# Deeper x/x2 staging, a re-timed layer-norm chain in the first row group, engine warm-ups, and one completion semaphore for adjacency tiles

A Trainium2 kernel in raw Bass, reviewed for correctness before it was run.

## The reference

~~~python
import numpy as np
import jax
import jax.numpy as jnp
def _softmax(x, axis=-1):
    return jax.nn.softmax(x, axis=axis)
def _gelu(x):
    return jax.nn.gelu(x, approximate=True)
def _silu(x):
    return jax.nn.silu(x)
def _sigmoid(x):
    return jax.nn.sigmoid(x)
def _layernorm(x, axis=-1, eps=1e-05):
    m = jnp.mean(x, axis=axis, keepdims=True)
    v = jnp.var(x, axis=axis, keepdims=True)
    return (x - m) / jnp.sqrt(v + eps)
def _scatter_add(tgt, idx, src, axis=0):
    return tgt.at[idx].add(src)
def _segment_sum(src, seg, n):
    return jax.ops.segment_sum(src, seg, n)
kernel_name = 'mk_adj_preln_d1_adj_r2_4c57ce'
def setup_inputs(seed: int=0):
    np.random.seed(seed)
    _w = jnp.asarray
    def _rec_inputs():
        import jax
        import jax.numpy as jnp
        _gk = jax.random.key(seed)
        x = -0.0005207 + 1.001 * jax.random.normal(jax.random.fold_in(_gk, 1), (4096, 128), jnp.float32)
        _a = jax.random.bernoulli(jax.random.fold_in(_gk, 2), 0.00390625, (4096, 4096))
        _a = jnp.logical_or(_a, jnp.eye(4096, dtype=bool))
        _af = _a.astype(jnp.float32)
        _af = _af * jax.random.uniform(jax.random.fold_in(_gk, 3), (4096, 4096), jnp.float32, 0.05, 1)
        adj = _af
        return (x, adj)
    x, adj = _rec_inputs()
    def _L0_gnn_setup():
        import jax, jax.numpy as jnp
        import numpy as np
        N = 4096
        D = 128
        L = 3
        def _cxin_conv(x, a, eps, W, b):
            ax = a @ x
            h = ax + (1.0 + eps[0]) * ax
            for i in range(L):
                h = jax.nn.relu(h @ W[i].T + b[i])
            return h
        key = jax.random.key(seed)
        ks = jax.random.split(key, 8)
        s = 1.0 / np.sqrt(D)
        return {'x1': jax.random.normal(ks[0], (N, D), jnp.float32), 'x2': jax.random.normal(ks[1], (N, D), jnp.float32), 'G1': jax.random.uniform(ks[2], (N, N), jnp.float32), 'G2': jax.random.uniform(ks[3], (N, N), jnp.float32), 'eps1': jnp.zeros((1,), jnp.float32), 'eps2': jnp.zeros((1,), jnp.float32), 'W1': jax.random.normal(ks[4], (L, D, D), jnp.float32) * s, 'b1': jnp.zeros((L, D), jnp.float32), 'W2': jax.random.normal(ks[5], (L, D, D), jnp.float32) * s, 'b2': jnp.zeros((L, D), jnp.float32), 'Wm': jax.random.normal(ks[6], (D, 2 * D), jnp.float32) * (1.0 / np.sqrt(2 * D)), 'bm': jnp.zeros((D,), jnp.float32)}
    _L0_gnn_all = _L0_gnn_setup()
    _L0_gnn_in = {k: v for k, v in _L0_gnn_all.items() if k in ('x2', 'eps1', 'eps2', 'W1', 'b1', 'W2', 'b2', 'Wm', 'bm')}
    del _L0_gnn_all
    return {'x': x, 'adj': adj, 'L0_gnn_x2': _L0_gnn_in['x2'], 'L0_gnn_eps1': _L0_gnn_in['eps1'], 'L0_gnn_eps2': _L0_gnn_in['eps2'], 'L0_gnn_W1': _L0_gnn_in['W1'], 'L0_gnn_b1': _L0_gnn_in['b1'], 'L0_gnn_W2': _L0_gnn_in['W2'], 'L0_gnn_b2': _L0_gnn_in['b2'], 'L0_gnn_Wm': _L0_gnn_in['Wm'], 'L0_gnn_bm': _L0_gnn_in['bm']}
def reference(x, adj, L0_gnn_x2, L0_gnn_eps1, L0_gnn_eps2, L0_gnn_W1, L0_gnn_b1, L0_gnn_W2, L0_gnn_b2, L0_gnn_Wm, L0_gnn_bm):
    import jax
    import jax.numpy as jnp
    def _L0_gnn_ref(x1, x2, G1, G2, eps1, eps2, W1, b1, W2, b2, Wm, bm):
        import jax, jax.numpy as jnp
        import numpy as np
        N = 4096
        D = 128
        L = 3
        def _cxin_conv(x, a, eps, W, b):
            ax = a @ x
            h = ax + (1.0 + eps[0]) * ax
            for i in range(L):
                h = jax.nn.relu(h @ W[i].T + b[i])
            return h
        out1 = _cxin_conv(x1, G1, eps1, W1, b1)
        out2 = _cxin_conv(x2, G2, eps2, W2, b2)
        merged = jnp.concatenate((out1, out2), axis=1)
        return merged @ Wm.T + bm
    h = jnp.maximum(_layernorm(x, axis=-1), 0.0)
    x = x + _L0_gnn_ref(h, L0_gnn_x2, adj, adj, L0_gnn_eps1, L0_gnn_eps2, L0_gnn_W1, L0_gnn_b1, L0_gnn_W2, L0_gnn_b2, L0_gnn_Wm, L0_gnn_bm)
    return x
_drawn_inputs = setup_inputs
def setup_inputs(seed=0):
    import zlib
    import numpy as np
    out = dict(_drawn_inputs(seed))
    spreads = {'L0_gnn_b1': (0.0, 0.301), 'L0_gnn_b2': (0.0, 0.302), 'L0_gnn_bm': (0.0, 0.1)}
    factors = {}
    for name, (base, spread) in spreads.items():
        noise = np.random.default_rng([zlib.crc32(name.encode()), seed]).standard_normal(out[name].shape)
        drawn = base * np.exp(spread * noise) if base else spread * noise
        out[name] = jnp.asarray(drawn.astype(out[name].dtype))
    for name, factor in factors.items():
        out[name] = (out[name] * factor).astype(out[name].dtype)
    return out
~~~

## The kernel before

This version passed the check below.

~~~python
from contextlib import ExitStack
import concourse.bass as bass
from concourse import mybir
F32 = mybir.dt.float32
F32R = mybir.dt.float32r
ALU = mybir.AluOpType
ACT = mybir.ActivationFunctionType
P = 128
ROWS = 512
KB_TILE = 4
RING = 4
STAGE = 2
LAYERS = 3
LN_EPS = 1e-5
POOL_FROM = 1
X2, H = 0, 1
def gnn_kernel(nc, adj_tiles, x, x2, x_t, weights_t, biases, eps, out_t):
    GROUPS, TILES = adj_tiles.shape[0], adj_tiles.shape[1]
    KBS = TILES * KB_TILE
    TILE_COLS = KB_TILE * ROWS
    CHUNK = KB_TILE * P
    MATS = 2 * LAYERS + 2
    PIECES = {0: KB_TILE, 1: 2}
    EARLY = [(t, p) for t, n in PIECES.items() for p in range(n - 1)]
    EVACS = 2 * (LAYERS + 1)
    assert x.shape == (P, KBS * P) and GROUPS * ROWS == x_t.shape[1] and TILES % RING == 0
    with ExitStack() as ctx:
        def sb(name, shape, dt=F32):
            return ctx.enter_context(nc.sbuf_tensor(name, shape, dt))
        def bank(name):
            return ctx.enter_context(nc.psum_tensor(name, [P, ROWS], F32))
        def sem(name):
            return ctx.enter_context(nc.semaphore(name))
        adj_raw = sb("adj_raw", [P, RING, TILE_COLS])
        adj_hi = sb("adj_hi", [P, RING, TILE_COLS], F32R)
        adj_lo = sb("adj_lo", [P, RING, TILE_COLS], F32R)
        feat_hi = sb("feat_hi", [P, 2, KBS * P], F32R)
        feat_lo = sb("feat_lo", [P, 2, KBS * P], F32R)
        x2_raw = sb("x2_raw", [P, STAGE, CHUNK])
        x_raw = sb("x_raw", [P, STAGE, CHUNK])
        x_norm = sb("x_norm", [P, CHUNK])
        stats = sb("stats", [P, KB_TILE, 6])
        mean_var = sb("mean_var", [P, KB_TILE, 2])
        variance = sb("variance", [P, KB_TILE])
        root = sb("root", [P, KB_TILE])
        root_inv = sb("root_inv", [P, KB_TILE])
        half_quot = sb("half_quot", [P, KB_TILE])
        std = sb("std", [P, KB_TILE])
        rstd = sb("rstd", [P, KB_TILE])
        w_raw = sb("w_raw", [P, MATS * P])
        w_hi = sb("w_hi", [P, MATS * P], F32R)
        w_lo = sb("w_lo", [P, MATS * P], F32R)
        bias = sb("bias", [P, 2 * LAYERS + 1])
        eps_sb = sb("eps_sb", [P, 2])
        agg_scale = sb("agg_scale", [P, 2])
        act_hi = sb("act_hi", [P, 2, ROWS], F32R)
        act_lo = sb("act_lo", [P, 2, ROWS], F32R)
        act_full = sb("act_full", [P, 2, ROWS])
        x_res = sb("x_res", [P, ROWS])
        y_sb = sb("y_sb", [P, ROWS])
        acc = [bank("acc_x2"), bank("acc_h")]
        layer_ps = [[bank(f"layer_ps{i}{b}") for b in (X2, H)] for i in range(2)]
        merge_ps = bank("merge_ps")
        adj_landed = [sem(f"adj_landed{s}") for s in range(RING)]
        early_landed = [sem(f"early_landed{n}") for n in range(len(EARLY))]
        x2_landed = [sem(f"x2_landed{s}") for s in range(STAGE)]
        x_landed = [sem(f"x_landed{s}") for s in range(STAGE)]
        w_landed = sem("w_landed")
        small_landed = sem("small_landed")
        adj_hi_done = sem("adj_hi_done")
        adj_lo_done = sem("adj_lo_done")
        early_hi_done = sem("early_hi_done")
        early_lo_done = sem("early_lo_done")
        tile_used = sem("tile_used")
        x2_hi_done = sem("x2_hi_done")
        x2_lo_done = sem("x2_lo_done")
        h_hi_done = sem("h_hi_done")
        h_lo_done = sem("h_lo_done")
        stats_done = sem("stats_done")
        moments_done = sem("moments_done")
        variance_done = sem("variance_done")
        root_done = sem("root_done")
        std_step = sem("std_step")
        norm_done = sem("norm_done")
        w_hi_done = sem("w_hi_done")
        w_lo_done = sem("w_lo_done")
        scale_part = sem("scale_part")
        scale_done = sem("scale_done")
        acc_done = [sem("acc_x2_done"), sem("acc_h_done")]
        layer_done = sem("layer_done")
        merge_done = sem("merge_done")
        act_hi_done = sem("act_hi_done")
        act_lo_done = sem("act_lo_done")
        act_full_done = sem("act_full_done")
        last_layer_done = [sem("last_layer_done_x2"), sem("last_layer_done_h")]
        last_full_done = sem("last_full_done")
        y_done = sem("y_done")
        res_in_y_out = sem("res_in_y_out")
        def mat(w, i):
            return w[:, i * P:(i + 1) * P]
        def layer_mat(i, b):
            return i if b == H else LAYERS + i
        def layer_bias(i, b):
            return bias[:, layer_mat(i, b):layer_mat(i, b) + 1]
        def chunk(feat, b, c):
            return feat[:, b, c * CHUNK:(c + 1) * CHUNK]
        def uses(g, t):
            return g * (TILES // RING) + t // RING + 1
        def pieces(t):
            n = PIECES.get(t, 1)
            return [(p * KB_TILE // n, KB_TILE // n, EARLY.index((t, p)) if p < n - 1 else None) for p in range(n)]
        block = ctx.enter_context(nc.Block())
        @block.sync
        def _(sp):
            def load_tile(g, t):
                sp.wait_ge(adj_lo_done, g * TILES + (t - RING + 1))
                sp.dma_start(adj_raw[:, t % RING, :], adj_tiles[g, t]).then_inc(adj_landed[t % RING], 16)
            def load_x2(c):
                if c >= STAGE:
                    sp.wait_ge(x2_hi_done, c - STAGE + 1)
                    sp.wait_ge(x2_lo_done, c - STAGE + 1)
                sp.dma_start(x2_raw[:, c % STAGE, :], x2[:, c * CHUNK:(c + 1) * CHUNK]).then_inc(x2_landed[c % STAGE], 16)
            def load_x(c):
                if c >= STAGE:
                    sp.wait_ge(norm_done, c - STAGE + 1)
                sp.dma_start(x_raw[:, c % STAGE, :], x[:, c * CHUNK:(c + 1) * CHUNK]).then_inc(x_landed[c % STAGE], 16)
            load_x2(0)
            for t in range(TILES):
                for k, n, early in pieces(t):
                    if t >= RING:
                        sp.wait_ge(adj_lo_done, t - RING + 1)
                    cols = slice(k * ROWS, (k + n) * ROWS)
                    sp.dma_start(adj_raw[:, t % RING, cols], adj_tiles[0, t, :, cols]).then_inc(
                        adj_landed[t % RING] if early is None else early_landed[early], 16)
                    if t == 0 and k == 0:
                        load_x(0)
                if t == 0:
                    load_x(1)
                    load_x2(1)
                elif t + 1 < TILES:
                    load_x2(t + 1)
                    load_x(t + 1)
            with sp.Fori(1, GROUPS) as g:
                for t in range(TILES):
                    load_tile(g, t)
        @block.gpsimd
        def _(pool):
            for c in range(POOL_FROM, TILES):
                pool.wait_ge(x2_landed[c % STAGE], 16 * (c // STAGE + 1))
                pool.wait_ge(x2_hi_done, c + 1)
                pool.tensor_tensor(chunk(feat_lo, X2, c), x2_raw[:, c % STAGE, :], chunk(feat_hi, X2, c),
                                   ALU.subtract).then_inc(x2_lo_done, 1)
        @block.scalar
        def _(act):
            def split_tile(g, t):
                act.wait_ge(adj_landed[t % RING], 16 * uses(g, t))
                act.wait_ge(tile_used, g * TILES + (t - RING + 1))
                act.activation(adj_hi[:, t % RING, :], adj_raw[:, t % RING, :], ACT.Copy).then_inc(adj_hi_done, 1)
            def split_piece(t, k, n, early):
                if early is None:
                    act.wait_ge(adj_landed[t % RING], 16 * uses(0, t))
                else:
                    act.wait_ge(early_landed[early], 16)
                if t >= RING:
                    act.wait_ge(tile_used, t - RING + 1)
                cols = slice(k * ROWS, (k + n) * ROWS)
                act.activation(adj_hi[:, t % RING, cols], adj_raw[:, t % RING, cols], ACT.Copy).then_inc(
                    adj_hi_done if early is None else early_hi_done, 1)
            def split_x2(c):
                act.wait_ge(x2_landed[c % STAGE], 16 * (c // STAGE + 1))
                act.activation(chunk(feat_hi, X2, c), x2_raw[:, c % STAGE, :], ACT.Copy).then_inc(x2_hi_done, 1)
            def root_of_variance(c):
                act.wait_ge(variance_done, c + 1)
                act.activation(root[:, :], variance[:, :], ACT.Sqrt).then_inc(root_done, 1)
            def split_h(c):
                act.wait_ge(norm_done, c + 1)
                act.activation(chunk(feat_hi, H, c), x_norm[:, :], ACT.Relu).then_inc(h_hi_done, 1)
            def take_aggregate(g, b):
                act.wait_ge(acc_done[b], g + 1)
                act.activation(act_full[:, b, :], acc[b][:, :], ACT.Copy,
                               scale=agg_scale[:, b:b + 1]).then_inc(act_full_done, 1)
            def take_layer(g, i, b):
                act.wait_ge(layer_done, g * (2 * LAYERS) + (2 * i + b + 1))
                act.activation(act_full[:, b, :], layer_ps[i % 2][b][:, :], ACT.Relu,
                               bias=layer_bias(i, b)).then_inc(act_full_done, 1)
            def rows(g):
                return bass.ds(g * ROWS, ROWS)
            def load_residual(g):
                act.dma_start(x_res[:, :], x_t[:, rows(g)]).then_inc(res_in_y_out, 16)
            def store(g):
                act.wait_ge(y_done, g + 1)
                act.dma_start(out_t[:, rows(g)], y_sb[:, :]).then_inc(res_in_y_out, 16)
            split_x2(0)
            for t in range(TILES):
                for n, piece in enumerate(pieces(t)):
                    split_piece(t, *piece)
                    if t == 0 and n == 0:
                        root_of_variance(0)
                if t == 0:
                    split_h(0)
                    split_x2(1)
                if t + 1 < TILES:
                    if t > 0:
                        split_x2(t + 1)
                    root_of_variance(t + 1)
                    split_h(t + 1)
                if t == 1:
                    act.dma_start(eps_sb[:, :], eps.to_broadcast([P, 2])).then_inc(small_landed, 16)
                    act.dma_start(bias[:, :], biases).then_inc(small_landed, 16)
                    act.dma_start(w_raw[:, :], weights_t).then_inc(w_landed, 16)
                    load_residual(0)
            act.wait_ge(w_landed, 16)
            act.activation(w_hi[:, :], w_raw[:, :], ACT.Copy).then_inc(w_hi_done, 1)
            act.wait_ge(small_landed, 32)
            act.wait_ge(scale_done, 2)
            with act.Fori(1, GROUPS) as g:
                for t in range(TILES):
                    split_tile(g, t)
                    if t == 1:
                        for b in (X2, H):
                            take_aggregate(g - 1, b)
                    if 3 <= t < 3 + LAYERS:
                        for b in (X2, H):
                            take_layer(g - 1, t - 3, b)
                store(g - 1)
                load_residual(g)
            take_aggregate(GROUPS - 1, X2)
            for i in range(LAYERS):
                act.wait_ge(last_layer_done[X2], i + 1)
                act.activation(act_full[:, X2, :], layer_ps[i % 2][X2][:, :], ACT.Relu,
                               bias=layer_bias(i, X2)).then_inc(act_full_done, 1)
            store(GROUPS - 1)
            act.wait_ge(res_in_y_out, 16 * 2 * GROUPS)
        @block.vector
        def _(dve):
            def split_tile(g, t):
                dve.wait_ge(adj_hi_done, g * TILES + (t + 1))
                dve.wait_ge(tile_used, g * TILES + (t - RING + 1))
                dve.tensor_tensor(adj_lo[:, t % RING, :], adj_raw[:, t % RING, :], adj_hi[:, t % RING, :],
                                  ALU.subtract).then_inc(adj_lo_done, 1)
            def split_activations(g, i):
                for b in (X2, H):
                    dve.wait_ge(act_full_done, g * EVACS + (2 * i + b + 1))
                    dve.tensor_copy(act_hi[:, b, :], act_full[:, b, :]).then_inc(act_hi_done, 1)
                    dve.wait_ge(act_hi_done, g * EVACS + (2 * i + b + 1))
                    dve.tensor_tensor(act_lo[:, b, :], act_full[:, b, :], act_hi[:, b, :],
                                      ALU.subtract).then_inc(act_lo_done, 1)
            def residual(g):
                dve.wait_ge(merge_done, g + 1)
                dve.wait_ge(res_in_y_out, 16 * (2 * g + 1))
                dve.scalar_tensor_tensor(out=y_sb[:, :], in0=merge_ps[:, :], scalar=bias[:, 2 * LAYERS:2 * LAYERS + 1],
                                         in1=x_res[:, :], op0=ALU.add, op1=ALU.add).then_inc(y_done, 1)
            def split_piece(t, k, n, early):
                if early is None:
                    dve.wait_ge(adj_hi_done, t + 1)
                else:
                    dve.wait_ge(early_hi_done, early + 1)
                if t >= RING:
                    dve.wait_ge(tile_used, t - RING + 1)
                cols = slice(k * ROWS, (k + n) * ROWS)
                dve.tensor_tensor(adj_lo[:, t % RING, cols], adj_raw[:, t % RING, cols], adj_hi[:, t % RING, cols],
                                  ALU.subtract).then_inc(adj_lo_done if early is None else early_lo_done, 1)
            def split_x2(c):
                dve.wait_ge(x2_hi_done, c + 1)
                dve.tensor_tensor(chunk(feat_lo, X2, c), x2_raw[:, c % STAGE, :], chunk(feat_hi, X2, c),
                                  ALU.subtract).then_inc(x2_lo_done, 1)
            def moments(c):
                dve.wait_ge(x_landed[c % STAGE], 16 * (c // STAGE + 1))
                for k in range(KB_TILE):
                    dve.bn_stats(stats[:, k, :], x_raw[:, c % STAGE, k * P:(k + 1) * P]).then_inc(stats_done, 1)
                for k in range(KB_TILE):
                    dve.wait_ge(stats_done, KB_TILE * c + k + 1)
                    dve.bn_aggr(mean_var[:, k, :], stats[:, k, :]).then_inc(moments_done, 1)
                dve.wait_ge(moments_done, KB_TILE * (c + 1))
                dve.tensor_scalar(variance[:, :], mean_var[:, :, 1], LN_EPS, None, ALU.add).then_inc(variance_done, 1)
            def normalise(c):
                dve.wait_ge(root_done, c + 1)
                dve.reciprocal(root_inv[:, :], root[:, :]).then_inc(std_step, 1)
                dve.wait_ge(std_step, 4 * c + 1)
                dve.scalar_tensor_tensor(out=half_quot[:, :], in0=variance[:, :], scalar=0.5, in1=root_inv[:, :],
                                         op0=ALU.mult, op1=ALU.mult).then_inc(std_step, 1)
                dve.wait_ge(std_step, 4 * c + 2)
                dve.scalar_tensor_tensor(out=std[:, :], in0=root[:, :], scalar=0.5, in1=half_quot[:, :],
                                         op0=ALU.mult, op1=ALU.add).then_inc(std_step, 1)
                dve.wait_ge(std_step, 4 * c + 3)
                dve.reciprocal(rstd[:, :], std[:, :]).then_inc(std_step, 1)
                dve.wait_ge(std_step, 4 * c + 4)
                for k in range(KB_TILE):
                    cols = slice(k * P, (k + 1) * P)
                    last = dve.tensor_scalar(x_norm[:, cols], x_raw[:, c % STAGE, cols], mean_var[:, k, 0:1],
                                             rstd[:, k:k + 1], ALU.subtract, ALU.mult)
                last.then_inc(norm_done, 1)
            def split_h(c):
                dve.wait_ge(norm_done, c + 1)
                dve.wait_ge(h_hi_done, c + 1)
                dve.scalar_tensor_tensor(out=chunk(feat_lo, H, c), in0=x_norm[:, :], scalar=0.0, in1=chunk(feat_hi, H, c),
                                         op0=ALU.max, op1=ALU.subtract).then_inc(h_lo_done, 1)
            split_x2(0)
            for t in range(TILES):
                for n, piece in enumerate(pieces(t)):
                    split_piece(t, *piece)
                    if t == 0 and n == 0:
                        moments(0)
                    if t == 0 and n == 1:
                        normalise(0)
                if t == 0:
                    split_h(0)
                if t + 1 < TILES:
                    if t + 1 < POOL_FROM:
                        split_x2(t + 1)
                    moments(t + 1)
                    normalise(t + 1)
                    split_h(t + 1)
            dve.wait_ge(w_hi_done, 1)
            dve.tensor_tensor(w_lo[:, :], w_raw[:, :], w_hi[:, :], ALU.subtract).then_inc(w_lo_done, 1)
            dve.wait_ge(small_landed, 32)
            for n, b in enumerate((H, X2)):
                dve.tensor_scalar(agg_scale[:, b:b + 1], eps_sb[:, n:n + 1], 1.0, 1.0, ALU.add,
                                  ALU.add).then_inc(scale_done, 1)
            with dve.Fori(1, GROUPS) as g:
                for t in range(TILES):
                    split_tile(g, t)
                    if t == 1:
                        split_activations(g - 1, 0)
                    if 3 <= t < 3 + LAYERS:
                        split_activations(g - 1, t - 2)
                    if t == 3 + LAYERS:
                        residual(g - 1)
            dve.wait_ge(acc_done[H], GROUPS)
            dve.tensor_scalar(act_full[:, H, :], acc[H][:, :], agg_scale[:, H:H + 1], None,
                              ALU.mult).then_inc(last_full_done, 1)
            for i in range(LAYERS):
                dve.wait_ge(last_layer_done[H], i + 1)
                dve.tensor_scalar(act_full[:, H, :], layer_ps[i % 2][H][:, :], layer_bias(i, H), 0.0,
                                  ALU.add, ALU.max).then_inc(last_full_done, 1)
            residual(GROUPS - 1)
        @block.tensor
        def _(pe):
            def add_blocks(b, t, k, n, lo_tile):
                for kb in range(t * KB_TILE + k, t * KB_TILE + k + n):
                    col = kb % KB_TILE * ROWS
                    rows = (adj_lo if lo_tile else adj_hi)[:, t % RING, col:col + ROWS]
                    for feat in (feat_hi,) if lo_tile else (feat_hi, feat_lo):
                        mm = pe.matmul(acc[b][:, :], feat[:, b, kb * P:(kb + 1) * P], rows,
                                       start=(kb == 0 and not lo_tile and feat is feat_hi),
                                       stop=(kb == KBS - 1 and lo_tile))
                return mm
            def aggregate_first(t):
                pe.wait_ge(x2_hi_done, t + 1)
                pe.wait_ge(x2_lo_done, t + 1)
                for k, n, early in pieces(t):
                    pe.wait_ge(*((adj_hi_done, t + 1) if early is None else (early_hi_done, early + 1)))
                    add_blocks(X2, t, k, n, False)
                    pe.wait_ge(*((adj_lo_done, t + 1) if early is None else (early_lo_done, early + 1)))
                    mm = add_blocks(X2, t, k, n, True)
                if t == TILES - 1:
                    mm.then_inc(acc_done[X2], 1)
                pe.wait_ge(h_hi_done, t + 1)
                pe.wait_ge(h_lo_done, t + 1)
                add_blocks(H, t, 0, KB_TILE, False)
                add_blocks(H, t, 0, KB_TILE, True).then_inc(acc_done[H] if t == TILES - 1 else tile_used, 1)
            def aggregate(g, t):
                pe.wait_ge(adj_hi_done, g * TILES + (t + 1))
                if t == 0:
                    pe.wait_ge(act_full_done, (g - 1) * EVACS + 1)
                add_blocks(X2, t, 0, KB_TILE, False)
                pe.wait_ge(adj_lo_done, g * TILES + (t + 1))
                mm = add_blocks(X2, t, 0, KB_TILE, True)
                if t == TILES - 1:
                    mm.then_inc(acc_done[X2], 1)
                if t == 0:
                    pe.wait_ge(act_full_done, (g - 1) * EVACS + 2)
                add_blocks(H, t, 0, KB_TILE, False)
                add_blocks(H, t, 0, KB_TILE, True).then_inc(acc_done[H] if t == TILES - 1 else tile_used, 1)
            def product(out, terms):
                parts = [(mat(w, i), a[:, b, :]) for w, a in ((w_hi, act_hi), (w_lo, act_hi), (w_hi, act_lo))
                         for i, b in terms]
                for n, (w, a) in enumerate(parts):
                    mm = pe.matmul(out[:, :], w, a, start=(n == 0), stop=(n == len(parts) - 1))
                return mm
            def layer(g, i):
                for b in (X2, H):
                    pe.wait_ge(act_lo_done, g * EVACS + (2 * i + b + 1))
                    product(layer_ps[i % 2][b], [(layer_mat(i, b), b)]).then_inc(layer_done, 1)
            def merge(g):
                pe.wait_ge(act_lo_done, g * EVACS + EVACS)
                product(merge_ps, [(2 * LAYERS + 1, X2), (2 * LAYERS, H)]).then_inc(merge_done, 1)
            for t in range(TILES):
                aggregate_first(t)
            pe.wait_ge(acc_done[H], 1)
            pe.nop().then_inc(tile_used, 1)
            pe.wait_ge(w_lo_done, 1)
            with pe.Fori(1, GROUPS) as g:
                for t in range(TILES):
                    aggregate(g, t)
                    if 1 <= t < 1 + LAYERS:
                        layer(g - 1, t - 1)
                    if t == 1 + LAYERS:
                        merge(g - 1)
                pe.wait_ge(acc_done[H], g + 1)
                pe.nop().then_inc(tile_used, 1)
            def last_operands_ready(i):
                return ((act_full_done, (GROUPS - 1) * EVACS + i + 1), (last_full_done, i + 1))
            for i in range(LAYERS):
                for b in (X2, H):
                    pe.wait_ge(*last_operands_ready(i)[b])
                    pe.matmul(layer_ps[i % 2][b][:, :], mat(w_raw, layer_mat(i, b)), act_full[:, b, :],
                              start=True, stop=True).then_inc(last_layer_done[b], 1)
            for b in (X2, H):
                pe.wait_ge(*last_operands_ready(LAYERS)[b])
                mm = pe.matmul(merge_ps[:, :], mat(w_raw, 2 * LAYERS + (b == X2)), act_full[:, b, :],
                               start=(b == X2), stop=(b == H))
            mm.then_inc(merge_done, 1)
def kernel(x, adj, L0_gnn_x2, L0_gnn_eps1, L0_gnn_eps2, L0_gnn_W1, L0_gnn_b1, L0_gnn_W2, L0_gnn_b2, L0_gnn_Wm,
           L0_gnn_bm):
    import numpy as np
    import concourse.bacc as bacc
    from concourse.bass_utils import run_bass_kernel_spmd
    x, adj, x2 = np.asarray(x), np.asarray(adj), np.asarray(L0_gnn_x2)
    n, d = x.shape
    groups, tiles = n // ROWS, n // (P * KB_TILE)
    adj_tiles = np.ascontiguousarray(
        adj.reshape(groups, ROWS, P, tiles, KB_TILE).transpose(0, 3, 2, 4, 1)).reshape(groups, tiles, P, KB_TILE * ROWS)
    w1, w2, wm = np.asarray(L0_gnn_W1), np.asarray(L0_gnn_W2), np.asarray(L0_gnn_Wm)
    weights_t = np.concatenate([w.T for w in w1] + [w.T for w in w2] + [wm[:, :d].T, wm[:, d:].T], axis=1)
    biases = np.concatenate([np.asarray(L0_gnn_b1).T, np.asarray(L0_gnn_b2).T, np.asarray(L0_gnn_bm)[:, None]], axis=1)
    eps = np.concatenate([np.asarray(L0_gnn_eps1), np.asarray(L0_gnn_eps2)])[None, :]
    arrays = {
        "adj_tiles": adj_tiles,
        "x": np.ascontiguousarray(x).reshape(P, -1),
        "x2": np.ascontiguousarray(x2).reshape(P, -1),
        "x_t": np.ascontiguousarray(x.T),
        "weights_t": np.ascontiguousarray(weights_t),
        "biases": np.ascontiguousarray(biases),
        "eps": np.ascontiguousarray(eps),
    }
    nc = bacc.Bacc("TRN2", target_bir_lowering=False, num_devices=1)
    args = [nc.dram_tensor(name, a.shape, mybir.dt.from_np(a.dtype), kind="ExternalInput").ap()
            for name, a in arrays.items()]
    args.append(nc.dram_tensor("y_t", (d, n), F32, kind="ExternalOutput").ap())
    gnn_kernel(nc, *args)
    r = run_bass_kernel_spmd(nc, [arrays], core_ids=[0])
    return np.ascontiguousarray(r.results[0]["y_t"].T)
~~~

## The change

The change shortens the first row group. The x and x2 chunks get four staging slots instead of two, the next chunk's `bn_stats` fill the gaps of the current chunk's standard-deviation chain, and `mean_var` is kept in two halves so that statistics can run one chunk ahead. Small dummy operations on GpSimd and ScalarE move first-use costs ahead of the real work. The last matmul of every tile now increments `tile_used` directly, so `acc_done[H]` and the TensorE wait-and-`nop` pair at each group end disappear.

~~~diff
--- before.py
+++ after.py
@@ -8,9 +8,9 @@
 P = 128
 ROWS = 512
 KB_TILE = 4
 RING = 4
-STAGE = 2
+STAGE = 4
 LAYERS = 3
 LN_EPS = 1e-5
 POOL_FROM = 1
 X2, H = 0, 1
@@ -39,9 +39,9 @@
         x2_raw = sb("x2_raw", [P, STAGE, CHUNK])
         x_raw = sb("x_raw", [P, STAGE, CHUNK])
         x_norm = sb("x_norm", [P, CHUNK])
         stats = sb("stats", [P, KB_TILE, 6])
-        mean_var = sb("mean_var", [P, KB_TILE, 2])
+        mean_var = sb("mean_var", [P, 2, KB_TILE, 2])
         variance = sb("variance", [P, KB_TILE])
         root = sb("root", [P, KB_TILE])
         root_inv = sb("root_inv", [P, KB_TILE])
         half_quot = sb("half_quot", [P, KB_TILE])
@@ -49,8 +49,10 @@
         rstd = sb("rstd", [P, KB_TILE])
         w_raw = sb("w_raw", [P, MATS * P])
         w_hi = sb("w_hi", [P, MATS * P], F32R)
         w_lo = sb("w_lo", [P, MATS * P], F32R)
+        pool_scratch = sb("pool_scratch", [P, 3])
+        act_scratch = sb("act_scratch", [P, 2])
         bias = sb("bias", [P, 2 * LAYERS + 1])
         eps_sb = sb("eps_sb", [P, 2])
         agg_scale = sb("agg_scale", [P, 2])
         act_hi = sb("act_hi", [P, 2, ROWS], F32R)
@@ -64,8 +66,10 @@
         adj_landed = [sem(f"adj_landed{s}") for s in range(RING)]
         early_landed = [sem(f"early_landed{n}") for n in range(len(EARLY))]
         x2_landed = [sem(f"x2_landed{s}") for s in range(STAGE)]
         x_landed = [sem(f"x_landed{s}") for s in range(STAGE)]
+        pool_scratch_set = sem("pool_scratch_set")
+        act_scratch_set = sem("act_scratch_set")
         w_landed = sem("w_landed")
         small_landed = sem("small_landed")
         adj_hi_done = sem("adj_hi_done")
         adj_lo_done = sem("adj_lo_done")
@@ -85,9 +89,9 @@
         w_hi_done = sem("w_hi_done")
         w_lo_done = sem("w_lo_done")
         scale_part = sem("scale_part")
         scale_done = sem("scale_done")
-        acc_done = [sem("acc_x2_done"), sem("acc_h_done")]
+        acc_x2_done = sem("acc_x2_done")
         layer_done = sem("layer_done")
         merge_done = sem("merge_done")
         act_hi_done = sem("act_hi_done")
         act_lo_done = sem("act_lo_done")
@@ -133,19 +137,19 @@
                     sp.dma_start(adj_raw[:, t % RING, cols], adj_tiles[0, t, :, cols]).then_inc(
                         adj_landed[t % RING] if early is None else early_landed[early], 16)
                     if t == 0 and k == 0:
                         load_x(0)
-                if t == 0:
-                    load_x(1)
-                    load_x2(1)
-                elif t + 1 < TILES:
+                if t + 1 < TILES:
                     load_x2(t + 1)
                     load_x(t + 1)
             with sp.Fori(1, GROUPS) as g:
                 for t in range(TILES):
                     load_tile(g, t)
         @block.gpsimd
         def _(pool):
+            pool.memset(pool_scratch[:, :], 0.0).then_inc(pool_scratch_set, 1)
+            pool.wait_ge(pool_scratch_set, 1)
+            pool.tensor_tensor(pool_scratch[:, 0:1], pool_scratch[:, 1:2], pool_scratch[:, 2:3], ALU.subtract)
             for c in range(POOL_FROM, TILES):
                 pool.wait_ge(x2_landed[c % STAGE], 16 * (c // STAGE + 1))
                 pool.wait_ge(x2_hi_done, c + 1)
                 pool.tensor_tensor(chunk(feat_lo, X2, c), x2_raw[:, c % STAGE, :], chunk(feat_hi, X2, c),
@@ -175,9 +179,12 @@
             def split_h(c):
                 act.wait_ge(norm_done, c + 1)
                 act.activation(chunk(feat_hi, H, c), x_norm[:, :], ACT.Relu).then_inc(h_hi_done, 1)
             def take_aggregate(g, b):
-                act.wait_ge(acc_done[b], g + 1)
+                if b == X2:
+                    act.wait_ge(acc_x2_done, g + 1)
+                else:
+                    act.wait_ge(tile_used, (g + 1) * TILES)
                 act.activation(act_full[:, b, :], acc[b][:, :], ACT.Copy,
                                scale=agg_scale[:, b:b + 1]).then_inc(act_full_done, 1)
             def take_layer(g, i, b):
                 act.wait_ge(layer_done, g * (2 * LAYERS) + (2 * i + b + 1))
@@ -189,22 +196,19 @@
                 act.dma_start(x_res[:, :], x_t[:, rows(g)]).then_inc(res_in_y_out, 16)
             def store(g):
                 act.wait_ge(y_done, g + 1)
                 act.dma_start(out_t[:, rows(g)], y_sb[:, :]).then_inc(res_in_y_out, 16)
-            split_x2(0)
+            act.wait_ge(act_scratch_set, 1)
+            act.activation(act_scratch[:, 0:1], act_scratch[:, 1:2], ACT.Sqrt)
             for t in range(TILES):
+                split_x2(t)
                 for n, piece in enumerate(pieces(t)):
                     split_piece(t, *piece)
                     if t == 0 and n == 0:
                         root_of_variance(0)
-                if t == 0:
-                    split_h(0)
-                    split_x2(1)
+                split_h(t)
                 if t + 1 < TILES:
-                    if t > 0:
-                        split_x2(t + 1)
                     root_of_variance(t + 1)
-                    split_h(t + 1)
                 if t == 1:
                     act.dma_start(eps_sb[:, :], eps.to_broadcast([P, 2])).then_inc(small_landed, 16)
                     act.dma_start(bias[:, :], biases).then_inc(small_landed, 16)
                     act.dma_start(w_raw[:, :], weights_t).then_inc(w_landed, 16)
@@ -263,55 +267,71 @@
             def split_x2(c):
                 dve.wait_ge(x2_hi_done, c + 1)
                 dve.tensor_tensor(chunk(feat_lo, X2, c), x2_raw[:, c % STAGE, :], chunk(feat_hi, X2, c),
                                   ALU.subtract).then_inc(x2_lo_done, 1)
-            def moments(c):
-                dve.wait_ge(x_landed[c % STAGE], 16 * (c // STAGE + 1))
-                for k in range(KB_TILE):
-                    dve.bn_stats(stats[:, k, :], x_raw[:, c % STAGE, k * P:(k + 1) * P]).then_inc(stats_done, 1)
+            def node_stats(c, k):
+                if k == 0:
+                    dve.wait_ge(x_landed[c % STAGE], 16 * (c // STAGE + 1))
+                dve.bn_stats(stats[:, k, :], x_raw[:, c % STAGE, k * P:(k + 1) * P]).then_inc(stats_done, 1)
+            def variances(c):
                 for k in range(KB_TILE):
                     dve.wait_ge(stats_done, KB_TILE * c + k + 1)
-                    dve.bn_aggr(mean_var[:, k, :], stats[:, k, :]).then_inc(moments_done, 1)
+                    dve.bn_aggr(mean_var[:, c % 2, k, :], stats[:, k, :]).then_inc(moments_done, 1)
                 dve.wait_ge(moments_done, KB_TILE * (c + 1))
-                dve.tensor_scalar(variance[:, :], mean_var[:, :, 1], LN_EPS, None, ALU.add).then_inc(variance_done, 1)
-            def normalise(c):
+                dve.tensor_scalar(variance[:, :], mean_var[:, c % 2, :, 1], LN_EPS, None, ALU.add).then_inc(variance_done, 1)
+            def normalise(c, next_stats):
+                def between(k):
+                    if next_stats:
+                        node_stats(c + 1, k)
                 dve.wait_ge(root_done, c + 1)
                 dve.reciprocal(root_inv[:, :], root[:, :]).then_inc(std_step, 1)
+                between(0)
                 dve.wait_ge(std_step, 4 * c + 1)
                 dve.scalar_tensor_tensor(out=half_quot[:, :], in0=variance[:, :], scalar=0.5, in1=root_inv[:, :],
                                          op0=ALU.mult, op1=ALU.mult).then_inc(std_step, 1)
+                between(1)
                 dve.wait_ge(std_step, 4 * c + 2)
                 dve.scalar_tensor_tensor(out=std[:, :], in0=root[:, :], scalar=0.5, in1=half_quot[:, :],
                                          op0=ALU.mult, op1=ALU.add).then_inc(std_step, 1)
+                between(2)
                 dve.wait_ge(std_step, 4 * c + 3)
                 dve.reciprocal(rstd[:, :], std[:, :]).then_inc(std_step, 1)
+                between(3)
                 dve.wait_ge(std_step, 4 * c + 4)
                 for k in range(KB_TILE):
                     cols = slice(k * P, (k + 1) * P)
-                    last = dve.tensor_scalar(x_norm[:, cols], x_raw[:, c % STAGE, cols], mean_var[:, k, 0:1],
+                    last = dve.tensor_scalar(x_norm[:, cols], x_raw[:, c % STAGE, cols], mean_var[:, c % 2, k, 0:1],
                                              rstd[:, k:k + 1], ALU.subtract, ALU.mult)
                 last.then_inc(norm_done, 1)
+                if next_stats:
+                    variances(c + 1)
             def split_h(c):
                 dve.wait_ge(norm_done, c + 1)
                 dve.wait_ge(h_hi_done, c + 1)
                 dve.scalar_tensor_tensor(out=chunk(feat_lo, H, c), in0=x_norm[:, :], scalar=0.0, in1=chunk(feat_hi, H, c),
                                          op0=ALU.max, op1=ALU.subtract).then_inc(h_lo_done, 1)
+            dve.memset(act_scratch[:, :], 1.0).then_inc(act_scratch_set, 1)
             split_x2(0)
-            for t in range(TILES):
-                for n, piece in enumerate(pieces(t)):
+            first, second, *rest = pieces(0)
+            split_piece(0, *first)
+            for k in range(KB_TILE):
+                node_stats(0, k)
+            variances(0)
+            split_piece(0, *second)
+            normalise(0, False)
+            for piece in rest:
+                split_piece(0, *piece)
+            split_h(0)
+            for k in range(KB_TILE):
+                node_stats(1, k)
+            variances(1)
+            for t in range(1, TILES):
+                if t < POOL_FROM:
+                    split_x2(t)
+                normalise(t, t + 1 < TILES)
+                for piece in pieces(t):
                     split_piece(t, *piece)
-                    if t == 0 and n == 0:
-                        moments(0)
-                    if t == 0 and n == 1:
-                        normalise(0)
-                if t == 0:
-                    split_h(0)
-                if t + 1 < TILES:
-                    if t + 1 < POOL_FROM:
-                        split_x2(t + 1)
-                    moments(t + 1)
-                    normalise(t + 1)
-                    split_h(t + 1)
+                split_h(t)
             dve.wait_ge(w_hi_done, 1)
             dve.tensor_tensor(w_lo[:, :], w_raw[:, :], w_hi[:, :], ALU.subtract).then_inc(w_lo_done, 1)
             dve.wait_ge(small_landed, 32)
             for n, b in enumerate((H, X2)):
@@ -325,9 +345,9 @@
                     if 3 <= t < 3 + LAYERS:
                         split_activations(g - 1, t - 2)
                     if t == 3 + LAYERS:
                         residual(g - 1)
-            dve.wait_ge(acc_done[H], GROUPS)
+            dve.wait_ge(tile_used, GROUPS * TILES)
             dve.tensor_scalar(act_full[:, H, :], acc[H][:, :], agg_scale[:, H:H + 1], None,
                               ALU.mult).then_inc(last_full_done, 1)
             for i in range(LAYERS):
                 dve.wait_ge(last_layer_done[H], i + 1)
@@ -353,26 +373,26 @@
                     add_blocks(X2, t, k, n, False)
                     pe.wait_ge(*((adj_lo_done, t + 1) if early is None else (early_lo_done, early + 1)))
                     mm = add_blocks(X2, t, k, n, True)
                 if t == TILES - 1:
-                    mm.then_inc(acc_done[X2], 1)
+                    mm.then_inc(acc_x2_done, 1)
                 pe.wait_ge(h_hi_done, t + 1)
                 pe.wait_ge(h_lo_done, t + 1)
                 add_blocks(H, t, 0, KB_TILE, False)
-                add_blocks(H, t, 0, KB_TILE, True).then_inc(acc_done[H] if t == TILES - 1 else tile_used, 1)
+                add_blocks(H, t, 0, KB_TILE, True).then_inc(tile_used, 1)
             def aggregate(g, t):
                 pe.wait_ge(adj_hi_done, g * TILES + (t + 1))
                 if t == 0:
                     pe.wait_ge(act_full_done, (g - 1) * EVACS + 1)
                 add_blocks(X2, t, 0, KB_TILE, False)
                 pe.wait_ge(adj_lo_done, g * TILES + (t + 1))
                 mm = add_blocks(X2, t, 0, KB_TILE, True)
                 if t == TILES - 1:
-                    mm.then_inc(acc_done[X2], 1)
+                    mm.then_inc(acc_x2_done, 1)
                 if t == 0:
                     pe.wait_ge(act_full_done, (g - 1) * EVACS + 2)
                 add_blocks(H, t, 0, KB_TILE, False)
-                add_blocks(H, t, 0, KB_TILE, True).then_inc(acc_done[H] if t == TILES - 1 else tile_used, 1)
+                add_blocks(H, t, 0, KB_TILE, True).then_inc(tile_used, 1)
             def product(out, terms):
                 parts = [(mat(w, i), a[:, b, :]) for w, a in ((w_hi, act_hi), (w_lo, act_hi), (w_hi, act_lo))
                          for i, b in terms]
                 for n, (w, a) in enumerate(parts):
@@ -386,20 +406,16 @@
                 pe.wait_ge(act_lo_done, g * EVACS + EVACS)
                 product(merge_ps, [(2 * LAYERS + 1, X2), (2 * LAYERS, H)]).then_inc(merge_done, 1)
             for t in range(TILES):
                 aggregate_first(t)
-            pe.wait_ge(acc_done[H], 1)
-            pe.nop().then_inc(tile_used, 1)
             pe.wait_ge(w_lo_done, 1)
             with pe.Fori(1, GROUPS) as g:
                 for t in range(TILES):
                     aggregate(g, t)
                     if 1 <= t < 1 + LAYERS:
                         layer(g - 1, t - 1)
                     if t == 1 + LAYERS:
                         merge(g - 1)
-                pe.wait_ge(acc_done[H], g + 1)
-                pe.nop().then_inc(tile_used, 1)
             def last_operands_ready(i):
                 return ((act_full_done, (GROUPS - 1) * EVACS + i + 1), (last_full_done, i + 1))
             for i in range(LAYERS):
                 for b in (X2, H):
~~~

## The check

The check is the build for the chip, then a run in the instruction-level simulator with its race detector on. The run must end, and the outputs must be finite and agree with the reference within bounds. The ways it can end:

A. it passes
B. a data race: two accesses to the same memory (SBUF, PSUM or DRAM) that nothing orders, a PSUM bank conflict among them
C. a semaphore race: a wait that different increments can meet, or an increment or clear that is not ordered with a wait and can change what the wait sees
D. deadlock or hang: instructions wait on each other for ever, whether the build finds the cycle, the simulator stops, or the run times out
E. NaN or inf turns up in an output or on the way
F. wrong values: finite, but they differ from the reference by more than the check allows
G. a read of memory that was never written or still holds another tile's data, or an access out of bounds
H. the build refuses the kernel: no space, an operand or instruction that the hardware rules do not allow, or a check of the builder such as low-precision accumulation
I. the chip stops the program with an error

## The review, before the run

**Space.** This is the tightest count.
- The three adjacency rings and two feature arrays take 5 × 32768 = 163840 bytes per partition.
- `x2_raw` and `x_raw` at `STAGE = 4` take 16384, `x_norm` 2048, and the weights 12288.
- The three `act_*` arrays take 12288, `x_res` and `y_sb` 4096, and the small tensors 320.
- The total is 211264. The Trainium skill's SBUF page gives about 208 KiB usable (212992).
- Padding all 13 small tensors to 128 bytes gives 212608, which still fits. PSUM stays at seven banks.

**tile_used.** Every tile's last H matmul increments it: 8 in group 0 and 8 in each of 7 trips, so 64.
- `dve.wait_ge(tile_used, GROUPS * TILES)` asks for 64.
- `take_aggregate(g - 1, H)` asks for 8g, which is the last H matmul of group g-1.
- TensorE is the only producer and increments in order.
- ScalarE reaches that wait after `split_tile(g, 1)`, which needs only 8g-2, so there is no cycle.
- `acc[H]` is rewritten only after `act_full_done` reaches (g-1)·8+2, as before.
- `acc_x2_done` gets one increment per group, eight in all.
- The removed wait and `nop` guarded nothing else. Ring slots are still freed by a matmul that follows every reader of the tile.

**x2_lo_done has two producers.** VectorE handles c=0 and GpSimd c≥1, so a wait for 1 must not be met by GpSimd.
- GpSimd's first increment needs `x2_hi_done` ≥ 2, from ScalarE's `split_x2(1)`.
- ScalarE reaches that after `split_h(0)`, which waits on `norm_done`. VectorE raises `norm_done` after its own `split_x2(0)`. The order holds.

**Staging reuse.**
- `load_x2(c)` waits for hi and lo counts of c-3, so both readers of chunk c-4 are done.
- `load_x(c)` waits `norm_done` ≥ c-3, after the last reader of that slot.
- The landed thresholds `16 * (c // STAGE + 1)` match two loads per slot. The second load cannot start before the first is consumed.

**Layer-norm chain on VectorE.** Chunk 0 and chunk 1 statistics are explicit. `normalise(1..6, True)` produces chunks 2..7, and `normalise(7, False)` ends the chain. This gives 32 `stats_done`, 32 `moments_done`, 8 `variance_done` and 32 `std_step`.
- `stats` is overwritten inside `normalise(c)`, after `variances(c)` waited for all four `bn_aggr`.
- `variance` and `root`: `variances(c + 1)` follows the `root_done` wait and the waits on both DVE readers. ScalarE rewrites `root` only after that `variance_done`.
- `mean_var` is written and read at `c % 2`, and the next chunk uses the other half.
- `x_norm`: `normalise(t + 1)` follows `split_h(t)`, which waited for ScalarE's read through `h_hi_done`.
- Every same-engine read-after-write keeps its semaphore wait. The inserted `bn_stats` sit before those waits and touch other buffers.

**Deadlock trace.**
- ScalarE at t=0 runs x2(0), piece 0, root(0), pieces 1–3, `split_h(0)`, root(1).
- VectorE runs x2(0), piece 0, variances(0), piece 1, `normalise(0)`, pieces 2–3, `split_h(0)`, variances(1). Each wait is met by an earlier step of the other.
- In later trips root(t+1) needs `variance_done` t+2, raised at the end of `normalise(t)`, before VectorE waits for tile t's hi parts.
- `node_stats(5, 0)` inside `normalise(4)` needs `load_x(5)`. Its SP prerequisites are `adj_lo_done` ≥ 1, x2 counts ≥ 2 and `norm_done` ≥ 2, all already met.
- At t=7 both splitters need `tile_used` ≥ 4. Tile 3's operands were all produced in trip 3.

**Warm-ups.** `act_scratch` is set to 1.0 and awaited before the Sqrt. `pool_scratch` is zeroed and awaited before the subtract. No read is uninitialised, and no result feeds an output.

**Shapes and numerics.** `mean_var[:, c % 2, :, 1]` is [P, 4], matching `variance`. The arithmetic is unchanged, including the final group's fp32 path.

The place deserving the least trust is SBUF capacity, with roughly 1.7 KB to spare before padding. The next is the ordering behind `x2_lo_done`.

Chances: A 88%, B 3%, C 3%, D 1%, E 0.5%, F 1%, G 0.5%, H 2.5%, I 0.5%.

Forecast: A.

## The result

The version passed the check.

## An earlier try

An earlier version of this change failed with a data race:

~~~text
RaceCondition: Single-core race (core 0)
WRITE(mean_var) without proper synchronization with prior op READ(mean_var) which is DVE instruction #42, but this WRITE is only synchronized with DVE instructions through #40.
Prior Instruction I-465 : DVE TensorScalarPtr wait:S[std_step]>=8 out=[dt.float32@x_norm_set:[[512, 128], [1, 128]]] in=[dt.float32@x_raw_set+512:[[2048, 128], [1, 128]], dt.float32@mean_var_set:[[8, 128], [1, 1]], dt.float32@rstd_set:[[4, 128], [1, 1]]] op0=AluOpType.subtract reverse0=False op1=AluOpType.mult reverse1=False apply_transpose=False is_tensor_scalar_addr=False is_scalar_tensor_tensor=False is_tensor_tensor_scan=False negate_second_output=False 
Current Instruction I-470 : DVE BNStatsAggregate wait:S[stats_done]>=9 out=[dt.float32@mean_var_set:[[8, 128], [1, 2]]] in=[dt.float32@stats_set:[[24, 128], [1, 6]]]  update:S[moments_done]++1
~~~

From that version to this one:

~~~diff
--- before.py
+++ after.py
@@ -40,7 +40,7 @@
         x_raw = sb("x_raw", [P, STAGE, CHUNK])
         x_norm = sb("x_norm", [P, CHUNK])
         stats = sb("stats", [P, KB_TILE, 6])
-        mean_var = sb("mean_var", [P, KB_TILE, 2])
+        mean_var = sb("mean_var", [P, 2, KB_TILE, 2])
         variance = sb("variance", [P, KB_TILE])
         root = sb("root", [P, KB_TILE])
         root_inv = sb("root_inv", [P, KB_TILE])
@@ -275,9 +275,9 @@
             def variances(c):
                 for k in range(KB_TILE):
                     dve.wait_ge(stats_done, KB_TILE * c + k + 1)
-                    dve.bn_aggr(mean_var[:, k, :], stats[:, k, :]).then_inc(moments_done, 1)
+                    dve.bn_aggr(mean_var[:, c % 2, k, :], stats[:, k, :]).then_inc(moments_done, 1)
                 dve.wait_ge(moments_done, KB_TILE * (c + 1))
-                dve.tensor_scalar(variance[:, :], mean_var[:, :, 1], LN_EPS, None, ALU.add).then_inc(variance_done, 1)
+                dve.tensor_scalar(variance[:, :], mean_var[:, c % 2, :, 1], LN_EPS, None, ALU.add).then_inc(variance_done, 1)
             def normalise(c, next_stats):
                 def between(k):
                     if next_stats:
@@ -299,7 +299,7 @@
                 dve.wait_ge(std_step, 4 * c + 4)
                 for k in range(KB_TILE):
                     cols = slice(k * P, (k + 1) * P)
-                    last = dve.tensor_scalar(x_norm[:, cols], x_raw[:, c % STAGE, cols], mean_var[:, k, 0:1],
+                    last = dve.tensor_scalar(x_norm[:, cols], x_raw[:, c % STAGE, cols], mean_var[:, c % 2, k, 0:1],
                                              rstd[:, k:k + 1], ALU.subtract, ALU.mult)
                 last.then_inc(norm_done, 1)
                 if next_stats:
~~~

## Why

**The mean statistics, where the earlier try broke.** The two versions differ only in `mean_var`: one buffer then, two halves chosen by `c % 2` now.

The tool message places the race. A wait for `std_step` at 8 is 4·1 + 4, and `x_raw_set+512` is slot 1, column 0. The reader is therefore the first `x_norm` instruction of `normalise(1, True)`. A wait for `stats_done` at 9 is 4·2 + 0 + 1, so the writer is the first `bn_aggr` of `variances(2)`.

Counting VectorE instructions from 1, the memset first and waits left out, that reader is #42. The reciprocal that writes `rstd` is #40. The strongest wait before the writer was `dve.wait_ge(std_step, 4 * c + 4)`, which reaches #40. The `stats_done` wait for 9 reaches only #35. Nothing waited for #42, although it comes earlier on the same engine, so program order alone did not satisfy the detector.

In the kernel before, `moments(t + 1)` came after `split_h(t)`, whose `dve.wait_ge(norm_done, c + 1)` covered the read. Moving the aggregation to the end of `normalise` put it ahead of that wait.

Now `variances(2)` writes half 0, last read by `normalise(0, False)` at #18 to #21. `split_h(0)` has already waited for `norm_done` 1, and the `std_step` waits reach #40. In general `variances(c + 1)` reuses the half read by `normalise(c - 1)`, and `split_h(c - 1)` lies between. By reading, a wait for `norm_done` c + 1 before `variances(c + 1)` would also have ordered the single buffer; that is not run.

**Why the other small buffers can stay single.**
- `variance` is read by ScalarE and by the `half_quot` step. The waits for `root_done` and for `std_step` 4c + 4 cover both before it is rewritten.
- `stats` is rewritten after `dve.wait_ge(moments_done, KB_TILE * (c + 1))`.
- `rstd` is rewritten by `normalise(c + 1)`, after `split_h(c)` waited for `norm_done`.
- `x_norm` has two readers. ScalarE's is covered by `h_hi_done`. VectorE's own read in `split_h(c)` is covered by the next chunk's `std_step` waits, because those increments come from later VectorE instructions.

**One semaphore for tiles.** Group 0 gives 8 increments of `tile_used` and seven trips give 56, so 64 in all. VectorE's final wait asks for `GROUPS * TILES`, which is 64. `take_aggregate(g - 1, H)` waits for 8g, reached only by the last H matmul of group g − 1. Leaving the old `acc_done[H] if t == TILES - 1` in place with the `nop` gone would have left each group one short. That slip is not run.

**Staging and space.** Slot c % 4 is reloaded after counts of c − 3, so chunk c − 4 has been consumed. The tensors come to 211264 bytes per partition, and the build accepted them. A fifth stage would add 4096 bytes against about 1,600 left of about 208 KiB; it is not run.

**Warm-ups.** `pool.wait_ge(pool_scratch_set, 1)` and `act.wait_ge(act_scratch_set, 1)` stand between each fill and its use. No result leaves the scratch tensors.

**Not settled.** Only the `mean_var` ordering was tested by a failing run. The other points rest on reading and on the single pass. No timing is shown, and whether the earlier overlap would have changed a value is not shown.

## On a chip

The pass does not show that the warm-ups or the deeper staging save time on a chip; nothing shown settles that. The Trainium skill's page "VectorE: DVE Perf Modes" reports stale same-engine read-after-write without a semaphore on trn2, and the code keeps a wait at each such step of the layer-norm chain. That page reports no measurement of the write-after-read that the earlier try was stopped for.

## The review in hindsight

The forecast was right. The deciding step for the place where the earlier try failed was "`mean_var` is written and read at `c % 2`, and the next chunk uses the other half."

That step stops half way. Each half is used again two chunks later, and no line that orders that reuse, `dve.wait_ge(norm_done, c + 1)` in `split_h(c - 1)` among them, was named for it. For `x_norm` the review covered ScalarE's read but not VectorE's own read in `split_h`, which the next `std_step` waits order.

"Every same-engine read-after-write keeps its semaphore wait" names one direction only. The earlier try failed on a same-engine write after a read. SBUF space was ranked as least to be trusted, while the re-timed buffers, where the earlier try failed, were not ranked.

## What to carry to other kernels

When a change moves the next chunk's work ahead of a wait, list every buffer that work writes and find, for each, the wait that covers each earlier reader, a reader on the same engine included. An old order may have been safe only because of a wait that now comes later. With two halves, check the reuse two chunks on as well as the next chunk. The race detector asked for a semaphore even between a read and a later write on one engine.
